# A change to a kernel

A Trainium2 kernel in Tile for eight cores. Each change is traced through the code before it is run; then its result is given, and at the end why.

## The inputs

From the reference program:

~~~python
kernel_name = 'mk_adj_preln_d1_adj_r2_5f6166'
_drawn_inputs = setup_float32
def setup_float32(seed: int=0):
    np.random.seed(seed)
    _w = jnp.asarray
    def _rec_inputs():
        import jax
        import jax.numpy as jnp
        _gk = jax.random.key(0)
        x = 7.22e-05 + 1 * jax.random.normal(jax.random.fold_in(_gk, 1), (64, 128, 1024), jnp.float32)
        _a = jax.random.bernoulli(jax.random.fold_in(_gk, 2), 0.03125, (128, 128))
        _a = jnp.logical_or(_a, jnp.swapaxes(_a, -1, -2))
        _a = jnp.logical_or(_a, jnp.eye(128, dtype=bool))
        _af = _a.astype(jnp.float32)
        _af = _af * jax.random.uniform(jax.random.fold_in(_gk, 3), (128, 128), jnp.float32, 0.05, 0.27663)
        adj = _af
        return (x, adj)
    x, adj = _rec_inputs()
    def _L0_gnn_setup():
        import jax, jax.numpy as jnp
        import numpy as np
        N, B, T = (1024, 16, 128)
        key = jax.random.key(0)
        k1, k2, k3, k4 = jax.random.split(key, 4)
        x = jax.random.normal(k1, (B, T, N), dtype=jnp.float32)
        weight = jax.random.normal(k2, (T, T), dtype=jnp.float32) * (1.0 / np.sqrt(T))
        bias = jax.random.normal(k3, (T,), dtype=jnp.float32) * 0.01
        u = jax.random.uniform(k4, (N * N, 2), dtype=jnp.float32, minval=1e-06, maxval=1.0 - 1e-06)
        gumbel = -jnp.log(-jnp.log(u))
        return {'x': x, 'weight': weight, 'bias': bias, 'gumbel': gumbel}
    _L0_gnn_all = _L0_gnn_setup()
    _L0_gnn_in = {k: v for k, v in _L0_gnn_all.items() if k in ('bias', 'gumbel')}
    del _L0_gnn_all
    return {'x': x, 'adj': adj, 'L0_gnn_bias': _L0_gnn_in['bias'], 'L0_gnn_gumbel': _L0_gnn_in['gumbel']}
def setup_float32(seed=0):
    import zlib
    import numpy as np
    out = dict(_drawn_inputs(seed))
    spreads = {}
    factors = {'L0_gnn_bias': 6.683, 'L0_gnn_gumbel': 5.902}
    for name, (base, spread) in spreads.items():
        noise = np.random.default_rng([zlib.crc32(name.encode()), seed]).standard_normal(out[name].shape)
        drawn = base * np.exp(spread * noise) if base else spread * noise
        out[name] = jnp.asarray(drawn.astype(out[name].dtype))
    for name, factor in factors.items():
        out[name] = (out[name] * factor).astype(out[name].dtype)
    return out
def setup_inputs():
    return {k: jnp.asarray(v).astype(jnp.bfloat16) for k, v in setup_float32(0).items()}
~~~

## The kernel

This version passes the check below.

~~~python
from concourse import mybir
import concourse.bass as bass
from concourse.libnrt import PhysicalAddress, logical_to_physical_core_id, get_dma_mask_from_physical
G = [list(range(8))]
BF = mybir.dt.bfloat16
F32 = mybir.dt.float32
U8 = mybir.dt.uint8
U16 = mybir.dt.uint16
ALU = mybir.AluOpType
ACT = mybir.ActivationFunctionType
NB = 8
def input_shard_spec():
    return {"x": (("core_a", "core_b", "hbm"), None, None)}
def peers(arm):
    rank = arm.logical % 8
    base = arm.logical - rank
    out = []
    for r in range(8):
        pa = PhysicalAddress.from_phys(logical_to_physical_core_id(base + r))
        out.append((pa.pnc, pa.rid, get_dma_mask_from_physical(arm.pa.phys, pa.phys)))
    return rank, out
def kernel(tc, ins, outs):
    nc = tc.nc
    x, wt, bias, gum = ins["x"], ins["adj"], ins["L0_gnn_bias"], ins["L0_gnn_gumbel"]
    out = outs[0]
    Pool = mybir.EngineType.Pool
    SP = mybir.EngineType.SP
    V, S, T, P = nc.vector, nc.scalar, nc.tensor, nc.gpsimd
    with tc.sbuf_pool(name="sbuf", bufs=1) as pool, tc.psum_pool(name="ps", bufs=7) as pp:
        def bank():
            return pp.tile([128, 512], F32, name="bank")
        def tl(shape, dt, name):
            return pool.tile(shape, dt, name=name)
        xs = tl([128, NB, 1024], BF, "xs")
        u = tl([128, NB, 1024], BF, "u")
        xw = tl([128, 8, NB, 128], BF, "xw")
        recv = tl([128, 7, NB, 1024], BF, "recv")
        slot = lambda i, a, b: recv[:, i, a:b, :].rearrange("p a b -> p (a b)")
        gc = slot(0, 2, 4).rearrange("p (k q j c) -> p k q j c", k=8, q=4, c=2)
        gr = slot(0, 4, 6)
        gp = slot(0, 6, 8).rearrange("p (c k d) -> p c k d", c=2, k=8)
        junk, junk2 = slot(1, 2, 3), slot(1, 4, 5)
        dg = slot(1, 3, 4).rearrange("p (b t) -> p b t", b=NB)
        nm8 = [slot(5, 2 + c, 3 + c).bitcast(U8).rearrange("p (r d k) -> p r d k", r=8, k=2) for c in range(4)]
        nmu = [slot(5, 2 + c, 3 + c).bitcast(U16) for c in range(4)]
        nmb = [slot(6, 2 + k, 3 + k) for k in range(6)] + [slot(4, 2 + k, 3 + k) for k in range(2)]
        rv = recv[:].rearrange("p r b n -> p r (b n)").rearrange("p r (q b n) -> p r q b n", q=4, b=NB)
        a2a = tl([128, 8, 128], BF, "a2a")
        hs = slot(1, 5, 6).rearrange("p (k d) -> p k d", k=8)
        xnt = tl([128, 128], BF, "xnt")
        xno = tl([128, 128], BF, "xno")
        xna = tl([128, 8, 128], BF, "xna")
        nmo = tl([128, 8, 128], BF, "nmo")
        nmo8 = tl([128, 4, 128, 2], U8, "nmo8")
        adjo = tl([128, 8, 128], BF, "adjo")
        ngd = tl([128, 8, 128], F32, "ngd")
        ngs = tl([128, 8, 128], F32, "ngs")
        qt = ngd[:].rearrange("p k d -> p (k d)").rearrange("p (a b) -> p a b", a=2)
        sqf = ngs[:].rearrange("p k d -> p (k d)")[:, 0:512].bitcast(BF).rearrange("p (k d) -> p k d", k=8)
        wsd = tl([128, 4, 8, 32], BF, "wsd")
        wa = [tl([128, 8, 8, 32], BF, f"wa{q}") for q in range(4)]
        drw = [tl([128, 8, 32], F32, f"drw{q}") for q in range(2)]
        dsb = tl([128, 128], F32, "dsb")
        degc = tl([128, 1], F32, "degc")
        dcol1 = tl([128, 1], F32, "dcol1")
        rn0 = tl([128, 1], F32, "rn0")
        simb = slot(2, 6, 8).bitcast(F32).rearrange("p (k d) -> p k d", k=8)
        xraw = tl([128, 128], BF, "xraw")
        rcol = tl([128, 8, 1], F32, "rcol")
        dcol = tl([128, 8, 1], F32, "dcol")
        idb = tl([128, 128], BF, "idb")
        idn = tl([128, 128], BF, "idn")
        idf = slot(3, 2, 3).bitcast(F32)[:, 0:128]
        onesb = tl([128, 128], BF, "onesb")
        onesf = tl([128, 128], F32, "onesf")
        ebig = tl([128, 128], BF, "ebig")
        wsb = tl([128, 128], BF, "wsb")
        wb = tl([128, NB, 128], BF, "wb")
        bsb = tl([128, 1], F32, "bsb")
        bsbb = tl([128, 1], BF, "bsbb")
        st = tl([128, NB, 2, 6], F32, "st")
        mv = tl([128, NB, 2], F32, "mv")
        rstd = tl([128, NB], F32, "rstd")
        asum = tl([128, NB], F32, "asum")
        nm32 = tl([128, NB], F32, "nm32")
        nmean = tl([128, NB], F32, "nmean")
        epst = tl([128, 1], F32, "epst")
        sq = slot(2, 2, 3).bitcast(F32)[:, 0:128]
        rn = tl([128, 1], F32, "rn")
        dmask = tl([128, 1], F32, "dmask")
        sqs = slot(3, 4, 5).bitcast(F32)[:, 0:128]
        dtmp = slot(2, 4, 5).bitcast(F32)[:, 0:128]
        fl = lambda t, a, b: t[:, a:b, :].rearrange("p k d -> p (k d)")
        pid = nc.sync.partition_id()
        pida = S.partition_id()
        pidp = P.partition_id()
        xv = x.rearrange("b t n -> t b n")
        gcp = gum.rearrange("(q k j z m) c -> q j k z (m c)", q=4, k=8, j=32, z=4)
        gvr = gum.rearrange("(i j) c -> i (j c)", j=1024)
        pieces = [(0, 0, 1), (0, 1, 2), (0, 2, 4), (0, 4, 6), (0, 6, 8)] + [(q, h, h + 4) for q in range(1, 4) for h in (0, 4)]
        res = u[:].rearrange("p b n -> p (b n)").rearrange("p (q b n) -> p q b n", q=4, b=NB)
        ov = out.rearrange("(r b) t n -> t r b n", r=8)
        def view(t, q, a, b):
            return t[:, q, a:b, :]
        def exchange(cc, send, get, first=(), hooks={}, base=14):
            n = len(pieces)
            for arm in tc.SwitchCoreId([Pool], n=128):
                rank, ps = peers(arm)
                p = ps[0]
                if rank == 0:
                    for f in first:
                        f()
                for i in (send if rank != 0 else get):
                    pc = pieces[i]
                    if rank != 0:
                        cc.remote_dma(view(rv[:, rank - 1], *pc), view(res, *pc), remote_sem=cc.sems[base + (rank - 1) * n + i], pid=p[0], routing_id=p[1], dma_engine_mask=p[2])
                        if i in hooks:
                            hooks[i]()
                    else:
                        for r in range(1, 8):
                            cc.wait_inc(cc.sems[base + (r - 1) * n + i], 16 if r < 4 else 8, acquire=[view(rv[:, r - 1], *pc)])
        def write(regs, eng):
            for arm in tc.Switch(regs, 8):
                if arm == 0:
                    for i, (q, a, b) in enumerate(pieces):
                        eng.dma_start(out=ov[:, 0, a:b, 256 * q:256 * q + 256], in_=view(res, q, a, b))
                        for r, e in ((1, 4), (4, 8)) if i < 5 else [(r, r + 1) for r in (1, 4, 5, 2, 3, 6, 7)]:
                            for a0 in range(a, b):
                                if e == r + 1:
                                    eng.dma_start(out=ov[:, r, a:b, 256 * q:256 * q + 256], in_=view(rv[:, r - 1], q, a, b))
                                    break
                                eng.dma_start(out=ov[:, r:e, a0, 256 * q:256 * q + 256], in_=rv[:, r - 1:e - 1, q, a0, :])
        def evac(q, a, n, ps):
            pin = ps[:, 0:256 * n].rearrange("p (b n) -> p b n", b=n)
            xo = xs[:, a:a + n, 256 * q:256 * q + 256]
            if q < 2:
                tt = qt[:, (a // 2) % 2, 256 * (a % 2):256 * (a % 2) + 256 * n].rearrange("p (b n) -> p b n", b=n)
                for i in range(n):
                    V.tensor_tensor(out=tt[:, i, :].rearrange("p (r j) -> p r j", r=8), in0=pin[:, i, :].rearrange("p (r j) -> p r j", r=8), in1=drw[q][:], op=ALU.mult)
                pin = tt
            V.scalar_tensor_tensor(out=res[:, q, a:a + n, :], in0=pin, scalar=bsb[:, 0:1], in1=xo, op0=ALU.add, op1=ALU.add)
        def main(q, a, n):
            ps = bank()
            for i in range(n):
                for k in range(8):
                    T.matmul(ps[:, 256 * i:256 * i + 256], lhsT=xw[:, k, a + i, :], rhs=wa[q][:, :, k, :], start=i == 0 and k == 0, stop=i == n - 1 and k == 7, skip_group_check=True)
            return ps
        wps = pp.tile([128, 512], F32, name="warm", bufs=1)
        def warm(n):
            for i in range(n):
                T.matmul(wps[:], lhsT=idb[:], rhs=xs[:, 0, 0:512], start=True, stop=True)
        with tc.manual_schedule(), tc.collective(replica_groups=G, shared_outs=[recv[:], a2a[:], xna[:], dcol[:], drw[0][:], drw[1][:], rcol[:]] + [w[:] for w in wa], sems=14 + 7 * len(pieces)) as cc:
            def bcast(dst, src, i, pat="R p f -> S p R f", **kw):
                return cc.remote_dma_broadcast_einops(dst, src, remote_sem=cc.sems[i], **(kw or dict(repeat=pat)))
            for b in range(NB):
                nc.sync.dma_start(out=xs[:, b, :], in_=xv[:, b, :])
                if b == 1:
                    nc.sync.dma_start(out=wsb[:], in_=wt[:, :])
            for q in range(4):
                nc.sync.dma_start(out=gr[32 * q:32 * q + 32, :], in_=gvr[bass.ds(pid * 32 + q * 256, 32), :])
            for q2 in range(4):
                for q in range(4):
                    nc.sync.dma_start(out=gc[32 * q2:32 * q2 + 32, :, q, :, :].rearrange("p k j c -> p k (j c)"), in_=gcp[q2][:, :, q, bass.ds(pid * 64, 64)])
            nc.sync.dma_start(out=bsbb[:], in_=bias.rearrange("(t o) -> t o", o=1))
            def diag(t, v, base):
                P.memset(t, base)
                P.affine_select(out=t, in_=t, compare_op=ALU.not_equal, fill=v, base=0, pattern=[[-1, 128]], channel_multiplier=1)
            diag(idb[:], 1.0, 0.0)
            diag(idn[:], -1.0, 0.0)
            diag(idf, 1.0, 0.0)
            diag(ebig[:], 1e30, 0.0)
            P.memset(onesb[:], 1.0)
            P.memset(onesf[:], 1.0)
            V.memset(epst[:], 1e-5)
            S.activation(out=rstd[:, 0:1], in_=epst[:], func=ACT.Sqrt)
            h0, h1 = bank(), bank()
            col = lambda t, b: t[:, b:b + 1]
            mean = {}
            def dve_sum(b):
                V.tensor_scalar(out=junk2, in0=xs[:, b, :], scalar1=1.0, scalar2=0.0, op0=ALU.mult, op1=ALU.add, accum_out=col(asum, b))
                V.tensor_scalar(out=col(nm32, b), in0=col(asum, b), scalar1=-1.0 / 32768, scalar2=None, op0=ALU.mult)
                V.tensor_scalar(out=col(nmean, b), in0=col(asum, b), scalar1=-1.0 / 1024, scalar2=None, op0=ALU.mult)
                mean[b] = (col(nmean, b), ALU.add)
            def act_sum(b):
                S.activation(out=junk, in_=xs[:, b, :], func=ACT.Identity, accum_out=col(asum, b))
                P.tensor_scalar(out=col(nm32, b), in0=col(asum, b), scalar1=-1.0 / 32768, scalar2=None, op0=ALU.mult)
                P.tensor_scalar(out=col(nmean, b), in0=col(asum, b), scalar1=-1.0 / 1024, scalar2=None, op0=ALU.mult)
                mean[b] = (col(nmean, b), ALU.add)
            def act_sq(b):
                S.activation(out=junk, in_=xs[:, b, :], func=ACT.Square, scale=1.0 / 32, bias=col(nm32, b), accum_out=mv[:, b, 1:2])
            def bns(b, h):
                V.bn_stats(out=st[:, b, h, :], in_=xs[:, b, 512 * h:512 * h + 512])
            def agg(b):
                V.bn_aggr(out=mv[:, b, :], in_=st[:, b, :, :])
                mean[b] = (mv[:, b, 0:1], ALU.subtract)
            def act_std(a, b):
                S.activation(out=rstd[:, a:b], in_=mv[:, a:b, 1], func=ACT.Sqrt, bias=epst[:])
            def mku(b):
                m, op0 = mean[b]
                V.tensor_scalar(out=u[:, b, :].rearrange("p (r q j) -> p r q j", r=8, q=4), in0=xs[:, b, :].rearrange("p (q r j) -> p r q j", q=4, r=8),
                                scalar1=m, scalar2=0.0, op0=op0, op1=ALU.max)
            def rec(a, b):
                V.reciprocal(out=rstd[:, a:b], in_=rstd[:, a:b])
            def mkdg(b, e):
                e.tensor_scalar(out=dg[:, b, :], in0=idb[:], scalar1=col(rstd, b), scalar2=None, op0=ALU.mult)
            def mkwb(b, e):
                e.tensor_scalar(out=wb[:, b, :], in0=wsb[:], scalar1=col(rstd, b), scalar2=None, op0=ALU.mult)
            def hmm(b):
                for h, hp in ((0, h0), (1, h1)):
                    T.matmul(hp[:], lhsT=dg[:, b, :], rhs=u[:, b, 512 * h:512 * h + 512], start=b == 0, stop=b == NB - 1)
            xwps = {}
            def xwmm(b, h):
                ps = xwps.get((b, h)) or bank()
                xwps[b, h] = ps
                for i in range(4):
                    k = 4 * h + i
                    T.matmul(ps[:, 128 * i:128 * i + 128], lhsT=u[:, b, 128 * k:128 * k + 128], rhs=wb[:, b, :], start=i == 0, stop=i == 3)
            def xwev(b, h):
                S.copy(xw[:, 4 * h:4 * h + 4, b, :], xwps[b, h][:].rearrange("p (k o) -> p k o", k=4))
            grv = gr.rearrange("p (q r j c) -> p c q r j", q=4, r=8, c=2)
            def gcopy(c, q):
                P.tensor_copy(gp[:, c, :, 32 * q:32 * q + 32], grv[:, c, q, :, :])
            dve_sum(0)
            act_sq(0)
            bns(1, 0)
            mku(0)
            bns(1, 1)
            agg(1)
            act_sum(2)
            act_std(0, 2)
            act_sum(4)
            act_sq(2)
            bns(3, 0)
            mku(1)
            bns(3, 1)
            rec(0, 2)
            mkdg(0, P)
            mkdg(1, P)
            mkwb(0, P)
            agg(3)
            mku(2)
            act_std(2, 4)
            act_sum(6)
            act_sq(4)
            bns(5, 0)
            mku(3)
            bns(5, 1)
            rec(2, 4)
            mkdg(2, P)
            mkdg(3, P)
            gcopy(0, 0)
            agg(5)
            mku(4)
            act_std(4, 6)
            act_sq(6)
            bns(7, 0)
            mku(5)
            bns(7, 1)
            rec(4, 6)
            mkdg(4, P)
            for q in range(1, 4):
                gcopy(0, q)
            agg(7)
            mku(6)
            act_std(6, 8)
            mku(7)
            mkdg(5, V)
            rec(6, 8)
            mkdg(6, V)
            mkdg(7, V)
            hmm(0)
            hmm(1)
            xwmm(0, 0)
            xwmm(0, 1)
            hmm(2)
            hmm(3)
            hmm(4)
            hmm(5)
            hmm(6)
            hmm(7)
            for q in range(4):
                S.copy(gp[:, 1, :, 32 * q:32 * q + 32], grv[:, 1, q, :, :])
            P.tensor_tensor(out=gp[:, 1, bass.ds(pidp, 1), :], in0=gp[:, 1, bass.ds(pidp, 1), :], in1=ebig[:].unsqueeze(1), op=ALU.subtract)
            mkwb(1, P)
            gps = [bank(), bank()]
            def gmm(h, a, b):
                for i in range(a, b):
                    o = gps[h][:, 128 * i:128 * i + 128]
                    T.matmul(o, lhsT=gp[:, 1, 4 * h + i, :], rhs=idb[:], start=i == 0, stop=False, skip_group_check=True)
                    T.matmul(o, lhsT=gp[:, 0, 4 * h + i, :], rhs=idn[:], start=False, stop=i == 3, skip_group_check=True)
            def gmin(a, b):
                V.tensor_tensor(out=fl(ngs, a, b), in0=gps[a // 4][:, 128 * (a % 4):128 * (a % 4) + 128 * (b - a)], in1=fl(ngd, a, b), op=ALU.min)
            gmm(0, 0, 4)
            gmm(1, 0, 4)
            xwmm(1, 0)
            V.tensor_copy(fl(hs, 0, 4), h0[:])
            S.copy(fl(hs, 4, 8), h1[:])
            inc = bcast(a2a[:], hs, 0, rearrange="R p S f -> S p R f")
            cc.wait_inc(cc.sems[0], inc, acquire=[a2a[:]])
            for b in range(2, 8):
                mkwb(b, V)
            for a in (0, 4):
                V.tensor_tensor(out=ngd[:, a:a + 4, :].rearrange("p k (q j) -> p k q j", q=4), in0=gc[:, a:a + 4, :, :, 1], in1=gc[:, a:a + 4, :, :, 0], op=ALU.subtract)
            gmin(0, 2)
            xwev(0, 0)
            xwev(0, 1)
            xwev(1, 0)
            sp = bank()
            for r in range(8):
                T.matmul(sp[:, 0:128], lhsT=a2a[:, r, :], rhs=idb[:], start=r == 0, stop=r == 7)
            raw = bank()
            for r in range(8):
                T.matmul(raw[:, 0:128], lhsT=idb[:], rhs=a2a[:, r, :], start=r == 0, stop=r == 7)
            S.activation(out=sq, in_=sp[:, 0:128], func=ACT.Square, accum_out=rn[:])
            S.activation(out=rn0[:], in_=rn[:], func=ACT.Sqrt)
            S.copy(xraw[:], raw[:, 0:128])
            inc = bcast(xna[:], xraw[:], 1)
            V.tensor_scalar(out=rn[:], in0=rn0[:], scalar1=6.4e-11, scalar2=None, op0=ALU.max)
            V.reciprocal(out=rn[:], in_=rn[:])
            V.tensor_scalar(out=xnt[:], in0=sp[:, 0:128], scalar1=rn[:], scalar2=None, op0=ALU.mult)
            gmin(2, 4)
            incr = bcast(rcol[:], rn[:], 12)
            npz = bank()
            T.matmul(npz[:, 0:128], lhsT=xnt[:], rhs=idb[:], start=True, stop=True)
            S.copy(xno[:], npz[:, 0:128])
            gmin(4, 8)
            cc.wait_inc(cc.sems[1], inc, acquire=[xna[:]])
            cc.wait_inc(cc.sems[12], incr, acquire=[rcol[:]])
            xwmm(1, 1)
            xwev(1, 1)
            T.matmul(wps[:, 0:256], lhsT=idb[:], rhs=xs[:, 0, 0:256], start=True, stop=True)
            xwps[2, 0] = bank()
            sims = [bank(), bank(), bank()]
            grp = {k: (sims[0], k) if k < 2 else (sims[1], k - 2) if k < 6 else (sims[2], k - 6) for k in range(8)}
            simk = lambda k: grp[k][0][:, 128 * grp[k][1]:128 * grp[k][1] + 128]
            for k in range(8):
                T.matmul(simk(k), lhsT=xna[:, k, :], rhs=xno[:], start=k in (0, 2, 6), stop=k in (1, 5, 7))
            for c in range(4):
                for k in (2 * c, 2 * c + 1):
                    V.scalar_tensor_tensor(out=nmo8[:, c, :, k % 2], in0=simk(k), scalar=rcol[:, k, :], in1=ngs[:, k, :], op0=ALU.mult, op1=ALU.is_gt)
                inc = bcast(nm8[c].rearrange("p r d k -> p r (d k)"), nmo8[:, c].rearrange("p d k -> p (d k)"), 2 + c)
                P.tensor_copy(nmo[:, 2 * c:2 * c + 2, :], nmo8[:, c].rearrange("p d k -> p k d"))
                for k in ((0, 1), (), (2, 3, 4, 5), (6, 7))[c]:
                    S.activation(out=simb[:, k, :], in_=simk(k), func=ACT.Copy, scale=rcol[:, k, :])
                if c < 3:
                    bh = ((2, 0), (2, 1), (3, 0))[c]
                    xwmm(*bh)
                    if c < 2:
                        xwev(*bh)
                    else:
                        warm(1)
            for c in range(4):
                cc.wait_inc(cc.sems[2 + c], inc, acquire=[nm8[c]])
            def mkadj(a, b):
                V.tensor_tensor(out=fl(adjo, a, b), in0=fl(simb, a, b), in1=fl(ngd, a, b), op=ALU.is_gt)
            def vlo(c):
                V.tensor_scalar(out=nmb[2 * c].bitcast(U16), in0=nmu[c], scalar1=1, scalar2=14, op0=ALU.bitwise_and, op1=ALU.logical_shift_left)
            def vhi(c):
                V.tensor_scalar(out=nmb[2 * c + 1].bitcast(U16), in0=nmu[c], scalar1=6, scalar2=0x4000, op0=ALU.logical_shift_left, op1=ALU.bitwise_and)
            def shi(c):
                S.activation(out=nmb[2 * c + 1].rearrange("p (r d) -> p r d", r=8), in_=nm8[c][:, :, :, 1], func=ACT.Copy, scale=2.0)
            for h in range(2):
                V.tensor_scalar(out=nmb[0].bitcast(U16)[:, 512 * h:512 * h + 512], in0=nmu[0][:, 512 * h:512 * h + 512], scalar1=1, scalar2=14, op0=ALU.bitwise_and, op1=ALU.logical_shift_left)
            for h in range(2):
                V.tensor_scalar(out=nmb[1].bitcast(U16)[:, 512 * h:512 * h + 512], in0=nmu[0][:, 512 * h:512 * h + 512], scalar1=6, scalar2=0x4000, op0=ALU.logical_shift_left, op1=ALU.bitwise_and)
            vlo(1)
            vhi(1)
            vlo(2)
            vhi(2)
            vlo(3)
            vhi(3)
            mkadj(0, 4)
            mkadj(4, 8)
            xwev(3, 0)
            cps = [bank(), bank()]
            for k, m in [(k, m) for k in range(4) for m in range(8)] + [(k, m) for g in (4, 6) for h in range(2) for k in (g, g + 1) for m in range(4 * h, 4 * h + 4)]:
                T.matmul(cps[m // 4][:, 128 * (m % 4):128 * (m % 4) + 128], lhsT=nmb[k][:, 128 * m:128 * m + 128], rhs=nmo[:, k, :],
                         start=k == 0 and m % 4 == 0, stop=k == 7 and m % 4 == 3, skip_group_check=True)
            def ps4(h, a, b):
                return cps[h][:].rearrange("p (m d) -> p m d", m=4)[:, :, a:b]
            wv = lambda q, n, k: wsd[:, q:q + n, k:k + 4, :].rearrange("p q k j -> p k q j")
            dv = lambda t, a, b: t[:, :, a:b].rearrange("p k (q j) -> p k q j", j=32)
            def wsq(h, q, n):
                a, b = 32 * q, 32 * (q + n)
                S.activation(out=sqf[:, 4 * h:4 * h + 4, a:b], in_=ps4(h, a, b), func=ACT.Square)
            def wmul(h, q, n):
                a, b = 32 * q, 32 * (q + n)
                V.tensor_tensor(out=wv(q, n, 4 * h), in0=dv(sqf[:, 4 * h:4 * h + 4], a, b), in1=dv(adjo[:, 4 * h:4 * h + 4], a, b), op=ALU.mult)
            def wsend(q, a=0, b=8):
                return bcast(wa[q][:, :, a:b, :].rearrange("p r k j -> p r (k j)"), wsd[:, q, a:b, :].rearrange("p k j -> p (k j)"), 7 + q)
            wsq(0, 0, 1)
            wsq(0, 1, 3)
            wsq(1, 0, 1)
            wsq(1, 1, 3)
            wmul(0, 0, 1)
            wmul(1, 0, 1)
            incq = wsend(0)
            wmul(0, 1, 3)
            wmul(1, 1, 3)
            for b, h in ((3, 1), (4, 0), (4, 1), (5, 0)):
                xwmm(b, h)
            xwev(3, 1)
            xwev(4, 0)
            dre = bank()
            for h in range(2):
                for q in range(4):
                    for k in range(4 * h, 4 * h + 4):
                        T.matmul(dre[32 * q:32 * q + 32, 0:1], lhsT=wsd[:, q, k, :], rhs=onesb[:, 0:1], start=k == 0, stop=k == 7, skip_group_check=True, tile_position=(0, 32 * q))
            V.tensor_scalar(out=degc[:], in0=dre[:, 0:1], scalar1=4.0, scalar2=None, op0=ALU.max)
            V.tensor_scalar(out=dmask[:], in0=dre[:, 0:1], scalar1=6.0, scalar2=None, op0=ALU.is_gt)
            V.reciprocal(out=degc[:], in_=degc[:])
            S.activation(out=dcol1[:], in_=degc[:], func=ACT.Sqrt, scale=dmask[:])
            inc = bcast(dcol[:], dcol1[:], 6)
            wsend(1, 0, 6)
            xwev(4, 1)
            xwmm(5, 1)
            xwmm(6, 0)
            warm(1)
            V.tensor_scalar(out=dtmp, in0=idf, scalar1=dcol1[:], scalar2=None, op0=ALU.mult)
            V.tensor_copy(bsb[:], bsbb[:])
            cc.wait_inc(cc.sems[6], inc, acquire=[dcol[:]])
            dp = bank()
            T.matmul(dp[:, 0:128], lhsT=onesf[:], rhs=dtmp, start=True, stop=True)
            S.copy(dsb[:], dp[:, 0:128])
            xwmm(6, 1)
            incd = bcast(drw[0][:], dsb[:, 0:32], 11)
            wsend(1, 6, 8)
            bcast(drw[1][:], dsb[:, 32:64], 13)
            for q in (2, 3):
                P.tensor_tensor(out=wsd[:, q, :, :], in0=wsd[:, q, :, :], in1=dsb[:, 32 * q:32 * q + 32].unsqueeze(1).broadcast_to([128, 8, 32]), op=ALU.mult)
            cc.wait_inc(cc.sems[11], incd, acquire=[drw[0][:]])
            cc.wait_inc(cc.sems[13], incd, acquire=[drw[1][:]])
            cc.wait_inc(cc.sems[7], incq, acquire=[wa[0][:]])
            cc.wait_inc(cc.sems[8], 2 * incq, acquire=[wa[1][:]])
            def wscale(q, ks, e):
                for k in ks:
                    if e is S:
                        S.activation(out=wa[q][:, :, k, :], in_=wa[q][:, :, k, :], func=ACT.Copy, scale=dcol[:, k, :])
                    else:
                        V.tensor_scalar(out=wa[q][:, :, k, :], in0=wa[q][:, :, k, :], scalar1=dcol[:, k, :], scalar2=None, op0=ALU.mult)
            wscale(0, (0, 1, 2, 4, 5, 6), V)
            wscale(0, (3, 7), S)
            xwev(5, 0)
            xwev(5, 1)
            xwev(6, 0)
            xwev(6, 1)
            pb = [bank(), bank()]
            for b, k in [(0, 0), (1, 0)] + [(0, k) for k in (1, 2, 3, 4, 5, 7, 6)] + [(1, k) for k in range(1, 8)]:
                T.matmul(pb[b][:, 0:256], lhsT=xw[:, k, b, :], rhs=wa[0][:, :, k, :], start=k == 0, stop=k == (6, 7)[b], skip_group_check=True)
            evac(0, 0, 1, pb[0])
            evac(0, 1, 1, pb[1])
            wscale(1, range(4), S)
            evac(0, 2, 1, main(0, 2, 1))
            evac(0, 3, 1, main(0, 3, 1))
            xwmm(7, 0)
            xwmm(7, 1)
            xwev(7, 0)
            xwev(7, 1)
            wscale(1, range(4, 6), V)
            evac(0, 4, 2, main(0, 4, 2))
            wscale(1, range(6, 8), V)
            evac(0, 6, 2, main(0, 6, 2))
            w23 = [lambda q=q: wsend(q) for q in (2, 3)]
            exchange(cc, range(5), (), w23, {2: w23[0], 4: w23[1]})
            exchange(cc, (), range(5))
            for q in range(2, 4):
                cc.wait_inc(cc.sems[7 + q], incq, acquire=[wa[q][:]])
            for q in range(1, 4):
                for a in range(0, 8, 2):
                    evac(q, a, 2, main(q, a, 2))
                    if q < 3 and a < 4:
                        wscale(q + 1, range(2 * a, 2 * a + 4), V)
            exchange(cc, range(5, len(pieces)), range(5, len(pieces)))
        with tc.manual_schedule():
            write({SP: pid}, nc.sync)
~~~

## The check

Each version is built for the chip and then run in the instruction-level simulator with its race detector on. The run must end, and the outputs must be finite and agree with the reference within bounds. A version can fail by a data race, a semaphore race, a deadlock, NaN or inf, wrong values, a read of memory that it has not written, or a refusal by the build. The simulator fills memory that was never written with NaN and refuses most reads of bytes that still belong to an earlier tile. Tile gives a tile its slot at its first write; tiles of one tag take their slots in the order in which the code first writes them, while other ready work may be reordered; a deadlock over slots is found when the kernel is built.

## Change 1, to the kernel above

~~~diff
--- before.py
+++ after.py
@@ -59,8 +59,9 @@
         sqf = ngs[:].rearrange("p k d -> p (k d)")[:, 0:512].bitcast(BF).rearrange("p (k d) -> p k d", k=8)
         wsd = tl([128, 4, 8, 32], BF, "wsd")
         wa = [tl([128, 8, 8, 32], BF, f"wa{q}") for q in range(4)]
-        drw = [tl([128, 8, 32], F32, f"drw{q}") for q in range(2)]
-        dsb = tl([128, 128], F32, "dsb")
+        drw = [tl([128, 8, 32], F32, f"drw{q}") for q in range(4)]
+        dgt = tl([128, 4, 8, 32], BF, "dgt")
+        dgq = [dgt[:, q] for q in range(4)]
         degc = tl([128, 1], F32, "degc")
         dcol1 = tl([128, 1], F32, "dcol1")
         rn0 = tl([128, 1], F32, "rn0")
@@ -70,9 +71,8 @@
         dcol = tl([128, 8, 1], F32, "dcol")
         idb = tl([128, 128], BF, "idb")
         idn = tl([128, 128], BF, "idn")
-        idf = slot(3, 2, 3).bitcast(F32)[:, 0:128]
+        idf = tl([128, 128], F32, "idf")[:]
         onesb = tl([128, 128], BF, "onesb")
-        onesf = tl([128, 128], F32, "onesf")
         ebig = tl([128, 128], BF, "ebig")
         wsb = tl([128, 128], BF, "wsb")
         wb = tl([128, NB, 128], BF, "wb")
@@ -89,7 +89,6 @@
         rn = tl([128, 1], F32, "rn")
         dmask = tl([128, 1], F32, "dmask")
         sqs = slot(3, 4, 5).bitcast(F32)[:, 0:128]
-        dtmp = slot(2, 4, 5).bitcast(F32)[:, 0:128]
         fl = lambda t, a, b: t[:, a:b, :].rearrange("p k d -> p (k d)")
         pid = nc.sync.partition_id()
         pida = S.partition_id()
@@ -120,24 +119,30 @@
                         for r in range(1, 8):
                             cc.wait_inc(cc.sems[base + (r - 1) * n + i], 16 if r < 4 else 8, acquire=[view(rv[:, r - 1], *pc)])
         def write(regs, eng):
+            def own(i):
+                q, a, b = pieces[i]
+                eng.dma_start(out=ov[:, 0, a:b, 256 * q:256 * q + 256], in_=view(res, q, a, b))
             for arm in tc.Switch(regs, 8):
                 if arm == 0:
+                    own(0)
+                    own(1)
                     for i, (q, a, b) in enumerate(pieces):
-                        eng.dma_start(out=ov[:, 0, a:b, 256 * q:256 * q + 256], in_=view(res, q, a, b))
-                        for r, e in ((1, 4), (4, 8)) if i < 5 else [(r, r + 1) for r in (1, 4, 5, 2, 3, 6, 7)]:
-                            for a0 in range(a, b):
-                                if e == r + 1:
-                                    eng.dma_start(out=ov[:, r, a:b, 256 * q:256 * q + 256], in_=view(rv[:, r - 1], q, a, b))
-                                    break
-                                eng.dma_start(out=ov[:, r:e, a0, 256 * q:256 * q + 256], in_=rv[:, r - 1:e - 1, q, a0, :])
+                        if i > 1:
+                            own(i)
+                        if i < 5:
+                            for r, e in ((1, 4), (4, 8)):
+                                for a0 in range(a, b):
+                                    eng.dma_start(out=ov[:, r:e, a0, 256 * q:256 * q + 256], in_=rv[:, r - 1:e - 1, q, a0, :])
+                        else:
+                            for r in (1, 2, 3, 4, 5, 6, 7):
+                                eng.dma_start(out=ov[:, r, a:b, 256 * q:256 * q + 256], in_=view(rv[:, r - 1], q, a, b))
         def evac(q, a, n, ps):
             pin = ps[:, 0:256 * n].rearrange("p (b n) -> p b n", b=n)
             xo = xs[:, a:a + n, 256 * q:256 * q + 256]
-            if q < 2:
-                tt = qt[:, (a // 2) % 2, 256 * (a % 2):256 * (a % 2) + 256 * n].rearrange("p (b n) -> p b n", b=n)
-                for i in range(n):
-                    V.tensor_tensor(out=tt[:, i, :].rearrange("p (r j) -> p r j", r=8), in0=pin[:, i, :].rearrange("p (r j) -> p r j", r=8), in1=drw[q][:], op=ALU.mult)
-                pin = tt
+            tt = qt[:, (a // 2) % 2, 256 * (a % 2):256 * (a % 2) + 256 * n].rearrange("p (b n) -> p b n", b=n)
+            for i in range(n):
+                V.tensor_tensor(out=tt[:, i, :].rearrange("p (r j) -> p r j", r=8), in0=pin[:, i, :].rearrange("p (r j) -> p r j", r=8), in1=drw[q][:], op=ALU.mult)
+            pin = tt
             V.scalar_tensor_tensor(out=res[:, q, a:a + n, :], in0=pin, scalar=bsb[:, 0:1], in1=xo, op0=ALU.add, op1=ALU.add)
         def main(q, a, n):
             ps = bank()
@@ -149,7 +154,7 @@
         def warm(n):
             for i in range(n):
                 T.matmul(wps[:], lhsT=idb[:], rhs=xs[:, 0, 0:512], start=True, stop=True)
-        with tc.manual_schedule(), tc.collective(replica_groups=G, shared_outs=[recv[:], a2a[:], xna[:], dcol[:], drw[0][:], drw[1][:], rcol[:]] + [w[:] for w in wa], sems=14 + 7 * len(pieces)) as cc:
+        with tc.manual_schedule(), tc.collective(replica_groups=G, shared_outs=[recv[:], a2a[:], xna[:], dcol[:], rcol[:]] + [w[:] for w in wa], sems=14 + 7 * len(pieces)) as cc:
             def bcast(dst, src, i, pat="R p f -> S p R f", **kw):
                 return cc.remote_dma_broadcast_einops(dst, src, remote_sem=cc.sems[i], **(kw or dict(repeat=pat)))
             for b in range(NB):
@@ -170,7 +175,6 @@
             diag(idf, 1.0, 0.0)
             diag(ebig[:], 1e30, 0.0)
             P.memset(onesb[:], 1.0)
-            P.memset(onesf[:], 1.0)
             V.memset(epst[:], 1e-5)
             S.activation(out=rstd[:, 0:1], in_=epst[:], func=ACT.Sqrt)
             h0, h1 = bank(), bank()
@@ -411,27 +415,22 @@
             V.reciprocal(out=degc[:], in_=degc[:])
             S.activation(out=dcol1[:], in_=degc[:], func=ACT.Sqrt, scale=dmask[:])
             inc = bcast(dcol[:], dcol1[:], 6)
-            wsend(1, 0, 6)
+            wsend(1)
+            wsend(2)
             xwev(4, 1)
             xwmm(5, 1)
             xwmm(6, 0)
-            warm(1)
-            V.tensor_scalar(out=dtmp, in0=idf, scalar1=dcol1[:], scalar2=None, op0=ALU.mult)
+            xwmm(6, 1)
             V.tensor_copy(bsb[:], bsbb[:])
             cc.wait_inc(cc.sems[6], inc, acquire=[dcol[:]])
-            dp = bank()
-            T.matmul(dp[:, 0:128], lhsT=onesf[:], rhs=dtmp, start=True, stop=True)
-            S.copy(dsb[:], dp[:, 0:128])
-            xwmm(6, 1)
-            incd = bcast(drw[0][:], dsb[:, 0:32], 11)
-            wsend(1, 6, 8)
-            bcast(drw[1][:], dsb[:, 32:64], 13)
-            for q in (2, 3):
-                P.tensor_tensor(out=wsd[:, q, :, :], in0=wsd[:, q, :, :], in1=dsb[:, 32 * q:32 * q + 32].unsqueeze(1).broadcast_to([128, 8, 32]), op=ALU.mult)
-            cc.wait_inc(cc.sems[11], incd, acquire=[drw[0][:]])
-            cc.wait_inc(cc.sems[13], incd, acquire=[drw[1][:]])
+            for q in range(4):
+                P.tensor_tensor(out=dgq[q], in0=idf[:, 32 * q:32 * q + 32].unsqueeze(1).broadcast_to([128, 8, 32]), in1=dcol[:].broadcast_to([128, 8, 32]), op=ALU.mult)
+            def drow(q):
+                ps = bank()
+                T.matmul(ps[:, 0:256], lhsT=onesb[:], rhs=dgq[q].rearrange("p k j -> p (k j)"), start=True, stop=True)
+                S.copy(drw[q][:].rearrange("p k j -> p (k j)"), ps[:, 0:256])
             cc.wait_inc(cc.sems[7], incq, acquire=[wa[0][:]])
-            cc.wait_inc(cc.sems[8], 2 * incq, acquire=[wa[1][:]])
+            cc.wait_inc(cc.sems[8], incq, acquire=[wa[1][:]])
             def wscale(q, ks, e):
                 for k in ks:
                     if e is S:
@@ -440,13 +439,20 @@
                         V.tensor_scalar(out=wa[q][:, :, k, :], in0=wa[q][:, :, k, :], scalar1=dcol[:, k, :], scalar2=None, op0=ALU.mult)
             wscale(0, (0, 1, 2, 4, 5, 6), V)
             wscale(0, (3, 7), S)
+            pb = [bank(), bank()]
+            def mm0(b, ks):
+                for k in ks:
+                    T.matmul(pb[b][:, 0:256], lhsT=xw[:, k, b, :], rhs=wa[0][:, :, k, :], start=k == 0, stop=k == (6, 7)[b], skip_group_check=True)
+            mm0(0, (0,))
+            mm0(1, (0,))
+            mm0(0, (1, 2, 3, 4))
+            drow(0)
+            mm0(0, (5, 7, 6))
+            mm0(1, range(1, 8))
             xwev(5, 0)
             xwev(5, 1)
             xwev(6, 0)
             xwev(6, 1)
-            pb = [bank(), bank()]
-            for b, k in [(0, 0), (1, 0)] + [(0, k) for k in (1, 2, 3, 4, 5, 7, 6)] + [(1, k) for k in range(1, 8)]:
-                T.matmul(pb[b][:, 0:256], lhsT=xw[:, k, b, :], rhs=wa[0][:, :, k, :], start=k == 0, stop=k == (6, 7)[b], skip_group_check=True)
             evac(0, 0, 1, pb[0])
             evac(0, 1, 1, pb[1])
             wscale(1, range(4), S)
@@ -456,12 +462,14 @@
             xwmm(7, 1)
             xwev(7, 0)
             xwev(7, 1)
+            for q in range(1, 4):
+                drow(q)
             wscale(1, range(4, 6), V)
             evac(0, 4, 2, main(0, 4, 2))
             wscale(1, range(6, 8), V)
             evac(0, 6, 2, main(0, 6, 2))
-            w23 = [lambda q=q: wsend(q) for q in (2, 3)]
-            exchange(cc, range(5), (), w23, {2: w23[0], 4: w23[1]})
+            w3 = lambda: wsend(3)
+            exchange(cc, range(5), (), (w3,), {4: w3})
             exchange(cc, (), range(5))
             for q in range(2, 4):
                 cc.wait_inc(cc.sems[7 + q], incq, acquire=[wa[q][:]])
~~~

### Trace

1. The diff, hunk by hunk.
 - Tiles: `drw` goes from two to four F32 tiles [128,8,32]. New `dgt` is BF [128,4,8,32] with views `dgq[q]`. `dsb`, `onesf` and `dtmp` go. `idf` leaves recv slot 3 for its own F32 tile.
 - `write`: own pieces 0 and 1 are stored first, and the peer order changes.
 - `evac`: the multiply by `drw[q]` now runs for every q.
 - `shared_outs` loses `drw`; semaphores 11 and 13 are unused.
 - `wsend(1)` becomes one send and `wsend(2)` moves earlier. `dp`, `dsb`, the `drw` broadcasts and Pool's scaling of `wsd[2..3]` go. Pool writes `dgq`; `drow` is added. The wait on sems[8] becomes `incq`.
 - `pb` matmuls are split around `drow(0)`; `xwev(5..6)` follow. `drow(1..3)` come after `xwev(7,1)`. Only `wsend(3)` remains in the exchange hooks.

2. Space, in bytes per partition. xs, u and xw are 3·16384 = 49152 and recv is 114688, together 163840. a2a, xna, nmo, adjo, wsd, dgt and wb are 7·2048 = 14336, giving 178176. ngd and ngs add 8192, giving 186368. wa adds 16384, giving 202752. drw adds 4096, giving 206848. nmo8 adds 1024, giving 207872. idf adds 512, and xnt, xno, xraw, idb, idn, onesb, ebig and wsb add 2048, giving 210432. st adds 384. The small columns, at 32 bytes each (mv 64), add about 512. The total is about 211328. The Trainium skill's SBUF page gives 224 KiB less 16 KiB of scratch, 212992. About 1.6 KiB remains.

3. Does `drow` give the right numbers? `dgq[q][s,k,j] = idf[s,32q+j]·dcol[s,k]`. Ones times this sums over s, leaving `dcol[32q+j,k]` on every partition. The old broadcast wrote `drw[q][p,R,j]` from rank R's `dsb[:, 32q+j]`, which is the same value. For q=3, j=31 the index is s=127, in range. Rounding dcol to bf16 costs at most about 0.4 percent of one factor, and the sum has one nonzero term, so nothing accumulates.

4. Is q=2,3 scaled exactly once? Formerly Pool scaled `wsd[:, 2..3]` before the send and `evac` skipped it. Now the Pool multiply is gone and `evac` multiplies for all q. `wscale` still applies the source factor `dcol[:,k]`. Each factor occurs once.

5. Operands. Pool's `tensor_tensor` reads two SBUF F32 views with zero steps and writes BF in SBUF, with no PSUM operand. The drow matmul has bf16 operands with N=256, 1 KiB of one bank. `S.copy` reads PSUM and writes SBUF F32. `evac` has one PSUM and one SBUF tensor. `qt` aliases `ngd`, whose last other reader is `mkadj`, earlier on V. `idf` is filled by `diag(idf, 1.0, 0.0)`, `onesb` by memset, and `dcol` is acquired by `wait_inc(cc.sems[6], ...)` before Pool's multiplies.

6. Semaphore values. sems[8] formerly took two sends, awaited at `2 * incq`. `wsend(1)` is now one send, awaited at `incq`. sems[9] gets `wsend(2)` once. sems[10] gets `w3` once per core: rank 0 through `first`, the others through hook 4. The second and third exchange calls pass neither. No value is met by different increments.

7. Could the lost waits let a peer overwrite rank 0's scratch inside `recv`? Pieces with q=0 land in rows 0 and 1 of a slot (8·256 = 2048 elements), where no scratch lies. Pieces with q≥1 land in rows 2 to 7, over gp, gc, nmb, simb and hs. A peer sends those only after its Pool waits on sems[9] and sems[10], which need rank 0's `wsend(3)`. That send reads `wsd[3]`, written by `wmul(h,1,3)`, which follows `mkadj` (simb) and `wsq` (all cps matmuls, hence nmb). The gp and gc readers lie before `nmo8`, which is before those. The two scratch areas used later, `dtmp` and old `idf`, no longer exist in recv. The chain holds without the removed Pool multiply.

8. Does early `wsend(2)` hit a busy buffer? Nothing touches `wa[2]` before its wait; `wscale(2, ...)` comes after `wait_inc(cc.sems[7 + q], incq, ...)`. `wsd[2]` is never written after `wmul`.

9. PSUM slots, tag `bank`, 7 of them, plus one for `warm`. First writes near the change are x31, x40, x41, x50, dre, x51, x60, x61, pb0, pb1, dr0. At dr0 the evacuations of x50, x51, x60 and x61 still lie ahead in the code. With pb0, pb1 and dr0 that makes exactly 7 live. dre's last readers, `degc` and `dmask`, come earlier, so one slot is free.
 Could dr0 be handed x50's slot instead? It is seven first writes back, and in a strict ring dr0 would wait for `xwev(5,0)`, which stands behind drw[0]'s `S.copy` on ScalarE: a cycle. Allocation is from released slots, not a fixed ring, so a free slot serves dr0.

10. Engine order around drow(0). ScalarE: wscale k=3 and 7, the drw[0] copy, then xwev(5,0). TensorE: mm0(0) up to k=4, then drow(0). mm0 needs k=3 from ScalarE, which precedes the copy; drow needs Pool's `dgq[0]`, which waits only for sems[6]. No cycle. `drow(1..3)` follow x70 and x71; each is copied at once, and by then xwev(5,0) to (6,1) and both pb banks have been released. `start` for drow touches its own bank, so pb0's open group keeps its bits.

11. Removed `warm(1)` leaves no reader of `wps`. In `exchange`, rank 0 sends `w3` before blocking, and peers send theirs after piece 4, before waiting on sems[10]; no circular wait.

12. `write`: own(0), own(1), then own(i) for i>1, so all 11 own pieces occur once. For i<5 ranges (1,4) and (4,8) cover ranks 1 to 7 per row; for i≥5 ranks 1 to 7 run singly. Each received view has its own acquire, so the changed peer order reads nothing early.

13. Weighing: no fault was followed to the end. The riskiest new access is dr0's bank, the seventh live one; dre's readers `degc` and `dmask` before it close that under free-slot allocation. The next risk is space, with about 1.6 KiB left. The forecast is a pass, with a slot deadlock as the main alternative.

Verdict before the run: it passes the check (chance of passing: 77 in 100).

### Result

The version passed the check.

## Why change 1 passed

A near version failed with a data race:

~~~text
concourse.bass_interp.WorkerRaceCondition: Worker process crashed during simulation: 1 (exit code 1)
Worker 1 raised bass_rust.RaceCondition: Multi-core race on recv_103: prior op issued by core 0, current op issued by core 4 (detected on core 0)
WRITE(recv_103) without proper synchronization with prior op READ(recv_103) which is core 0 Pool instruction #38, but this WRITE is only synchronized with core 0 Pool instructions through #37.
[cut]
~~~

From that version to this one:

~~~diff
--- before.py
+++ after.py
@@ -63,5 +63,4 @@
         dgt = tl([128, 4, 8, 32], BF, "dgt")
         dgq = [dgt[:, q] for q in range(4)]
-        dsb = tl([128, 128], F32, "dsb")
         degc = tl([128, 1], F32, "degc")
         dcol1 = tl([128, 1], F32, "dcol1")
@@ -73,7 +72,6 @@
         idb = tl([128, 128], BF, "idb")
         idn = tl([128, 128], BF, "idn")
-        idf = slot(3, 2, 3).bitcast(F32)[:, 0:128]
+        idf = tl([128, 128], F32, "idf")[:]
         onesb = tl([128, 128], BF, "onesb")
-        onesf = tl([128, 128], F32, "onesf")
         ebig = tl([128, 128], BF, "ebig")
         wsb = tl([128, 128], BF, "wsb")
@@ -92,5 +90,4 @@
         dmask = tl([128, 1], F32, "dmask")
         sqs = slot(3, 4, 5).bitcast(F32)[:, 0:128]
-        dtmp = slot(2, 4, 5).bitcast(F32)[:, 0:128]
         fl = lambda t, a, b: t[:, a:b, :].rearrange("p k d -> p (k d)")
         pid = nc.sync.partition_id()
@@ -179,5 +176,4 @@
             diag(ebig[:], 1e30, 0.0)
             P.memset(onesb[:], 1.0)
-            P.memset(onesf[:], 1.0)
             V.memset(epst[:], 1e-5)
             S.activation(out=rstd[:, 0:1], in_=epst[:], func=ACT.Sqrt)
~~~

The easiest break is the lifetime of `idf`. The change moves its last reader from the `dtmp` line on VectorE to Pool's four `dgq` multiplies, issued after core 0's `wsend(1)` and `wsend(2)`. The new line `idf = tl([128, 128], F32, "idf")[:]` keeps those reads out of `recv`.

The near version kept `slot(3, 2, 3)`. Core 4 writes index `rank - 1` = 3, and its piece (1, 0, 4) covers elements 2048 to 3071 of that slot; `idf` occupies 2048 to 2303. From core 0 that piece needs `dcol`, `wsend(1)` and, through `wscale(2, ...)` ahead of `evac(1, 2, 2, ...)` on VectorE, `wsend(2)`. All precede the multiplies, so nothing orders core 4's write after them. The message matches: a write to `recv_103` issued by core 4, synchronized with core 0's Pool only through #37, against a read at #38, likely the first `dgq` multiply.

In the kernel before the change, `dtmp` read `idf`, `dp` followed, and core 0's `drw` broadcasts fed every peer's `evac`, so the write came later. The change removes that chain.

The deciding rule, for the `cc.wait_inc` calls here: they hold no engine themselves, and later accesses to their `acquire=` buffers wait. The other scratch under q=1 is last read before `wsend(1)`.

On a chip. No chip run of this version is shown, and a pass in the simulator leaves that open.

The trace in hindsight. Step 7 decided it, by noting that old `idf` and `dtmp` "no longer exist in recv". Its general chain is false: "a peer sends those only after its Pool waits on sems[9] and sems[10], which need rank 0's `wsend(3)`". These waits hold no engine, and pieces (1, 0, 4) and (1, 4, 8) need `wa[1]` and `wa[2]`, not `wa[3]`. Hence "The chain holds without the removed Pool multiply" rests on a wrong cause; for q=1 the order comes from rank 0's `wsend(1)`, whose `wsd[1]` follows `mkadj` and all `cps` matmuls. Step 9 rested on a guess about slot allocation; the pass shows the build found no slot cycle. Step 11's "before blocking" and "before waiting on sems[10]" repeat step 7's mistake, since those waits hold no engine; its finding of no circular wait stands. The sum of 211328 bytes recounts correctly, and the build accepted the space.

To carry over. When a change moves the last read of scratch lying inside a peer-written buffer, check that a send the peer's write depends on follows that read. Count a `wait_inc` like those here for accesses to its `acquire=` buffers, not as holding an engine.
